# A change to a kernel

A Trainium2 kernel in Tile for eight cores. Each change is traced through the code before it is run; then its result is given, and at the end why.

## The inputs

From the reference program:

~~~python
kernel_name = 'mk_seq_preln_d1_jaxref_r2_58f5d5'
~~~

The reference program's inputs, by name, type and shape, before any split over the cores:

~~~text
L0_attn_hidden_states: bfloat16 [4, 1024, 1024]
L0_attn_Wq: bfloat16 [1024, 1024]
L0_attn_bq: bfloat16 [1024]
L0_attn_Wk: bfloat16 [1024, 1024]
L0_attn_bk: bfloat16 [1024]
L0_attn_Wv: bfloat16 [1024, 1024]
L0_attn_bv: bfloat16 [1024]
L0_ffn_weight: bfloat16 [1024, 1024]
L0_ffn_scale_weight: bfloat16 [1024]
L0_ffn_bias: bfloat16 [1024]
~~~

## The kernel

This version passes the check below.

~~~python
import concourse.bass as bass
from concourse import mybir
from concourse.masks import make_identity
from concourse.libnrt import (
    PhysicalAddress,
    get_dma_mask_from_physical,
    logical_to_physical_core_id,
)
F32 = mybir.dt.float32
BF = mybir.dt.bfloat16
ALU = mybir.AluOpType
ACT = mybir.ActivationFunctionType
AX = mybir.AxisListType
GROUP = [list(range(8))]
HEADS = ("core_b", "hbm")
def input_shard_spec():
    return {
        "L0_attn_hidden_states": ("core_a", HEADS, None),
        "L0_attn_Wq": (None, HEADS),
        "L0_attn_Wk": (None, HEADS),
        "L0_attn_Wv": (None, HEADS),
        "L0_attn_bq": (HEADS,),
        "L0_attn_bk": (HEADS,),
    }
def kernel(tc, ins, outs):
    nc = tc.nc
    x = ins["L0_attn_hidden_states"]
    out = outs[0]
    P = 128
    with (
        tc.sbuf_pool(name="const", bufs=1) as cp,
        tc.sbuf_pool(name="work", bufs=1) as wp,
        tc.sbuf_pool(name="stream", bufs=3) as sp,
        tc.psum_pool(name="psum", bufs=2) as pp,
        tc.tile_pool(name="dram", bufs=1, space=bass.MemoryType.DRAM) as dp,
    ):
        def ps(tag, shape, dt, bufs):
            return pp.tile(shape, dt, name=tag, tag=tag, bufs=bufs)
        ident = cp.tile([P, P], BF, name="ident")
        make_identity(nc, ident[:])
        strip = cp.tile([P, 64], BF, name="strip")
        nc.vector.memset(strip[:], 0.0)
        for s in range(2):
            nc.vector.memset(strip[64 * s : 64 * s + 64, 31 + s : 32 + s], 1.0)
        pfx = cp.tile([32, 32], BF, name="pfx")
        nc.vector.memset(pfx[:], 0.0)
        for c in (8, 16, 24):
            nc.vector.tensor_tensor(pfx[:, c:32], pfx[:, c:32], ident[0:32, 0 : 32 - c], op=ALU.add)
        forced = cp.tile([32, 256], F32, name="forced")
        nc.vector.memset(forced[:], 0.0)
        nc.vector.memset(forced[:, 255:256], 1.0)
        nc.vector.memset(forced[0:24, 255:256], 0.0)
        nc.vector.memset(forced[0:8, 0:1], 1.0)
        iota1 = cp.tile([P, 64], BF, name="iota1")
        nc.gpsimd.iota(iota1[:], pattern=[[1, 64]], base=1, channel_multiplier=0,
                       allow_small_or_imprecise_dtypes=True)
        mhalf = cp.tile([P, 8], F32, name="mhalf")
        nc.vector.memset(mhalf[:], -0.5)
        W = {}
        for k in "qkv":
            W[k] = cp.tile([P, 8, 256], BF, name="w" + k)
        def load_w(k):
            nc.scalar.dma_start(out=W[k][:], in_=ins["L0_attn_W" + k].rearrange("(a p) c -> p a c", p=P))
        xo = [[cp.tile([P, 1024], BF, name=f"xo{p}{t}") for t in range(2)] for p in range(2)]
        for p in range(2):
            for t in range(2):
                nc.sync.dma_start(out=xo[p][t][:], in_=x[p, t * P : (t + 1) * P, :])
        load_w("q")
        brow = cp.tile([P, 2, 2], BF, name="brow")
        with nc.allow_non_contiguous_dma(reason="small bias columns"):
            nc.scalar.dma_start(out=brow[:, 0, :], in_=ins["L0_attn_bq"].rearrange("(m p) -> p m", p=P))
            nc.scalar.dma_start(out=brow[:, 1, :], in_=ins["L0_attn_bk"].rearrange("(m p) -> p m", p=P))
        bcol = cp.tile([P, 2, 2], F32, name="bcol")
        nc.vector.tensor_copy(bcol[:], brow[:])
        load_w("k")
        load_w("v")
        bvb = cp.tile([P, 1024], BF, name="bvb")
        fbb = cp.tile([P, 1024], BF, name="fbb")
        scl_b = cp.tile([P, 8], BF, name="scl_b")
        scl = cp.tile([P, 8], F32, name="scl")
        def layer_norm(src, dst):
            st = sp.tile([P, 2, 6], F32, name="st")
            for c in range(2):
                nc.vector.bn_stats(st[:, c, :], src[:, c * 512 : (c + 1) * 512])
            mv = sp.tile([P, 2], F32, name="mv")
            nc.vector.bn_aggr(mv[:], st[:])
            rs2 = sp.tile([P, 1], F32, name="rs2")
            nc.vector.tensor_scalar(mv[:, 1:2], mv[:, 1:2], 1e-5, None, op0=ALU.add)
            nc.gpsimd.tensor_tensor(rs2[:], mv[:, 1:2], mhalf[:, 0:1], op=ALU.pow)
            nc.vector.tensor_scalar(dst, src, mv[:, 0:1], rs2[:, 0:1], op0=ALU.subtract, op1=ALU.mult)
        def transpose8(src, dst3, eng):
            tp = ps("tp", [P, 8, P], BF, 2)
            for a in range(8):
                nc.tensor.transpose(tp[:, a, :], src[:, a * P : (a + 1) * P], ident[:])
            if eng == 0:
                nc.vector.tensor_copy(dst3, tp[:])
            else:
                nc.scalar.copy(dst3, tp[:])
        pts = [cp.tile([P, 8, 256], BF, name=f"pt{i}") for i in range(2)]
        for t in pts:
            nc.gpsimd.memset(t[64:128, 0, 0:128], 0.0)
            nc.gpsimd.memset(t[0:64, 0, 128:256], 0.0)
        QK = sp.tile([P, 8, 1024], BF, name="QK", tag="big", bufs=3)
        QA = QK[0:65, 0:4, :]
        KA = QK[0:65, 4:8, :]
        nc.gpsimd.memset(KA[64:65, :, :], 1.0)
        VAs = [cp.tile([P, 8, 4, 65], BF, name=f"VA{i}") for i in range(2)]
        for t in VAs:
            nc.gpsimd.memset(t[:, :, :, 64:65], 1.0)
        gblk = [cp.tile([P, P], BF, name=f"gblk{i}") for i in range(2)]
        for t in gblk:
            nc.gpsimd.memset(t[:], 0.0)
        def vkeys(j):
            return slice(j * P - 64, j * P + 64)
        def big(name):
            return sp.tile([P, 8, 1024], BF, name=name, tag="big", bufs=3)
        xnT = [None, None]
        QT = [wp.tile([P, 2, 1024], BF, name=f"QT{i}") for i in range(2)]
        KT = [wp.tile([P, 2, 1024], BF, name=f"KT{i}") for i in range(2)]
        ul = [wp.tile([P, 8, 256], BF, name=f"ul{i}") for i in range(2)]
        q2s = [None, None]
        nmx = [wp.tile([P, 4, 8], BF, name=f"nmx{i}") for i in range(2)]
        def group(arm):
            root = arm.logical - arm.logical % 4
            return arm.logical % 4, [logical_to_physical_core_id(root + d) for d in range(4)]
        def ports(src, dst):
            return get_dma_mask_from_physical(src, dst)
        def spread(sem, dst, pieces, acquire):
            for arm in tc.SwitchCoreId([mybir.EngineType.Pool], n=128):
                r, peers = group(arm)
                me = int(arm) % 128
                for d in range(4):
                    pa = PhysicalAddress.from_phys(peers[d])
                    tcc.remote_dma(dst(r), pieces(d), remote_sem=sem, pid=pa.pnc, routing_id=pa.rid,
                                   dma_engine_mask=ports(me, peers[d]))
                tcc.wait_inc(sem, sum(bin(ports(q, me)).count("1") for q in peers), acquire=[acquire])
        xns = {}
        def ln_own(p, t):
            xn = sp.tile([P, 1024], BF, name="xn", tag="xn", bufs=2)
            layer_norm(xo[p][t][:], xn[:])
            xns[p, t] = xn
        def share_x(p, t):
            stg = sp.tile([P, 8, P], BF, name="stg", tag="stg", bufs=2)
            transpose8(xns[p, t][:], stg[:], 1)
            spread(xsem[2 * p + t], lambda r: xnT[p][:, 2 * r + t, :, :], lambda d: stg[:], xnT[p][:])
        def proj(p, k, bi, dst, halves=(0, 1)):
            for n in halves:
                for m in range(2):
                    acc = ps("mm", [P, 512], F32, 2)
                    for a in range(8):
                        nc.tensor.matmul(acc[:].rearrange("p (b q) -> p b q", q=P), W[k][:, a, m * P : (m + 1) * P],
                                         xnT[p][:, 4 * n : 4 * n + 4, a, :], start=a == 0, stop=a == 7)
                    d = slice(n * 512, (n + 1) * 512)
                    nc.scalar.activation(dst[:, m, d], acc[:], ACT.Identity, bias=bcol[:, bi, m : m + 1])
                    if k == "q":
                        nc.scalar.activation(q2s[p][:, m, d], acc[:], ACT.Square, bias=bcol[:, bi, m : m + 1])
                    yield
        def alloc_q2(p):
            q2s[p] = sp.tile([P, 2, 1024], BF, name="q2", tag="t4", bufs=3)
        def do_q(p, halves=(0, 1)):
            return proj(p, "q", 0, QT[p], halves)
        def qa(p):
            for s in range(2):
                nc.sync.dma_start(out=QA[0:64, s::2, :], in_=QT[p][64 * s : 64 * s + 64, :, :])
        def do_k(p):
            return proj(p, "k", 1, KT[p])
        def ka(p):
            for s in range(2):
                nc.sync.dma_start(out=KA[0:64, s::2, :], in_=KT[p][64 * s : 64 * s + 64, :, :])
        def do_v(p):
            for j in range(8):
                acc = ps("mm", [P, 512], F32, 2)
                for a in range(8):
                    for s in range(2):
                        blk = (7 * s if j == 0 else j - 1 + s)
                        lo = 64 * s if j == 0 else 64 - 64 * s
                        nc.tensor.matmul(acc[64 * s : 64 * s + 64, 0:256], xnT[p][:, blk, a, lo : lo + 64],
                                         W["v"][:, a, :], start=a == 0, stop=a == 7)
                nc.scalar.copy(VAs[p][:, j, :, 0:64], acc[:, 0:256].rearrange("p (h d) -> p h d", d=64))
                yield
        def pass1(p):
            for m in range(2):
                for i in range(4):
                    accs = [ps("sc", [P, 512], F32, 2), ps("gs", [P, 512], F32, 2)]
                    for bb in range(2):
                        b = 2 * i + bb
                        for s in range(2):
                            q = QT[p][64 * s : 64 * s + 64, m, b * P : (b + 1) * P]
                            o = accs[s][:, bb * 256 : (bb + 1) * 256]
                            kk = KT[p][64 * s : 64 * s + 64, m, :]
                            if b == 0:
                                nc.tensor.matmul(o[:, 64:256], q, kk[:, 0:192], start=True, stop=True)
                                nc.tensor.matmul(o[:, 0:64], q, kk[:, 0:64], start=True, stop=True)
                            elif b == 7:
                                nc.tensor.matmul(o[:, 0:192], q, kk[:, 832:1024], start=True, stop=True)
                                nc.tensor.matmul(o[:, 192:256], q, kk[:, 960:1024], start=True, stop=True)
                            else:
                                nc.tensor.matmul(o, q, kk[:, b * P - 64 : b * P + 192], start=True, stop=True)
                    for s in range(2):
                        nc.vector.tensor_reduce(nmx[p][:, 2 * m + s, 2 * i : 2 * i + 2],
                                                accs[s][:].rearrange("p (b k) -> p b k", k=256),
                                                axis=AX.X, op=ALU.max, negate=True)
                    yield
                maxrow(p, m)
        def maxrow(p, m):
            tpm = ps("tp", [P, 8, P], BF, 2)
            nc.tensor.transpose(tpm[0:16, 0, :], nmx[p][:, 2 * m : 2 * m + 2, :].rearrange("p h b -> p (h b)"),
                                ident[:])
            nmT = sp.tile([16, P], BF, name="nmT", bufs=4)
            nc.vector.tensor_copy(nmT[:], tpm[0:16, 0, :])
            nmTs[p, m] = nmT
        nmTs = {}
        def put_max(p):
            for m in range(2):
                nc.sync.dma_start(out=QA[64:65, 2 * m : 2 * m + 2, :].rearrange("o h (b q) -> o (h b) q", q=P),
                                  in_=nmTs[p, m][:])
        def pass2(p):
            VA = VAs[p]
            for h in range(4):
                pt = pts[h % 2]
                for i in range(4):
                    acc = ps("sc", [P, 512], F32, 2)
                    for jj in range(2):
                        j = 2 * i + jj
                        o = acc[:, jj * 256 : (jj + 1) * 256]
                        if j == 0:
                            for s in range(2):
                                nc.tensor.matmul(o[64 * s : 64 * s + 64, s * P : (s + 1) * P],
                                                 KA[:, h, 960 * s : 960 * s + 64], QA[:, h, 896 * s : 896 * s + P],
                                                 start=True, stop=True)
                        else:
                            nc.tensor.matmul(o, KA[:, h, vkeys(j)], QA[:, h, (j - 1) * P : (j + 1) * P],
                                             start=True, stop=True)
                    if i == 0:
                        nc.scalar.activation(pt[0:64, 0, 0:128], acc[0:64, 0:128], ACT.Exp, scale=0.125)
                        nc.scalar.activation(pt[64:128, 0, 128:256], acc[64:128, 128:256], ACT.Exp, scale=0.125)
                        nc.scalar.activation(pt[:, 1, :], acc[:, 256:512], ACT.Exp, scale=0.125)
                    else:
                        nc.scalar.activation(pt[:, 2 * i : 2 * i + 2, :].rearrange("p a k -> p (a k)"), acc[:],
                                             ACT.Exp, scale=0.125)
                    if i % 2:
                        yield
                for i in range(2):
                    pvb = ps("mm", [P, 512], F32, 2)
                    pv = pvb[:, 0:260].rearrange("p (b d) -> p b d", d=65)
                    for bb in range(4):
                        b = 4 * i + bb
                        nc.tensor.matmul(pv[:, bb, :], pt[:, b, (0 if b == 0 else 128) : (128 if b == 0 else 256)],
                                         VA[:, b, h, :], start=True, stop=False)
                        j = (b + 1) % 8
                        hs = 128 if b == 7 else 0
                        nc.tensor.matmul(pv[:, bb, :], pt[:, j, hs : hs + 128], VA[:, j, h, :], start=False, stop=True)
                    rv = sp.tile([P, 4, 1], F32, name="rv")
                    nc.vector.reciprocal(rv[:], pv[:, :, 64:65])
                    nc.vector.tensor_tensor(rv[:], rv[:], nmk[:, p, 4 * i : 4 * i + 4, h], op=ALU.mult)
                    nc.vector.tensor_tensor(ul[p][:, 4 * i : 4 * i + 4, h * 64 : h * 64 + 64], pv[:, :, 0:64],
                                            rv[:].to_broadcast([P, 4, 64]), op=ALU.mult)
                    yield
        def norms():
            n2 = wp.tile([32, 256], F32, name="n2")
            acc = ps("mm", [P, 512], F32, 2)
            k = 0
            for p in range(2):
                for m in range(2):
                    for c in range(4):
                        o = 8 * c + 4 * p + 2 * m
                        nc.tensor.matmul(acc[0:32, 0:256], strip[:, 31 - o : 63 - o],
                                         q2s[p][:, m, c * 256 : (c + 1) * 256], start=k == 0, stop=k == 15)
                        k += 1
            nc.scalar.copy(n2[:], acc[0:32, 0:256])
            return n2
        cdram = dp.tile([32, 64], F32, name="cdram")
        rkT = wp.tile([P, 2, 8, 4, 1], BF, name="rkT")
        nmk = wp.tile([P, 2, 8, 4, 1], F32, name="nmk")
        def topk(n2):
            nw = [wp.tile([32, 256], F32, name=f"nw{i}") for i in range(2)]
            def rounds(src, dst):
                for r in range(8):
                    nc.vector.max(dst[:, r * 8 : r * 8 + 8], src[:])
                    if r < 7:
                        nc.vector.match_replace(nw[r % 2][:], dst[:, r * 8 : r * 8 + 8], src[:], -1.0)
                        src = nw[r % 2]
                    yield
            c64 = wp.tile([32, 64], F32, name="c64")
            yield from rounds(n2, c64)
            nc.sync.dma_start(out=cdram[:], in_=c64[:])
            cand = wp.tile([32, 256], F32, name="cand")
            for c in range(4):
                (nc.sync if c % 2 else nc.scalar).dma_start(
                    out=cand[8 * c : 8 * c + 8, :].rearrange("r (c k) -> r c k", k=64),
                    in_=cdram[:].rearrange("(c r) k -> r c k", r=8))
            for _ in range(9):
                yield
            m8 = wp.tile([32, 64], F32, name="m8")
            yield from rounds(cand, m8)
            mask = nw[0]
            nc.vector.scalar_tensor_tensor(mask[:], n2[:], m8[:, 61:62], forced[:], op0=ALU.is_ge, op1=ALU.max)
            rank = nw[1]
            nc.vector.tensor_tensor_scan(rank[:], mask[:], mask[:], 0.0, op0=ALU.add, op1=ALU.max)
            cnt = wp.tile([32, 1], BF, name="cnt")
            nc.vector.tensor_copy(cnt[:], rank[:, 255:256])
            acc = ps("mm", [P, 512], F32, 2)
            nc.tensor.matmul(acc[0:32, 0:1], pfx[:], cnt[:], start=True, stop=True)
            off = wp.tile([32, 1], F32, name="off")
            nc.vector.tensor_copy(off[:], acc[0:32, 0:1])
            nc.vector.scalar_tensor_tensor(rank[:], rank[:], off[:, 0:1], mask[:], op0=ALU.add, op1=ALU.mult)
            rk = wp.tile([32, 256], BF, name="rk")
            nc.vector.scalar_tensor_tensor(rk[:], rank[:], 64.0, rank[:], op0=ALU.is_le, op1=ALU.mult)
            tpr = ps("tp", [P, 8, P], BF, 2)
            for f in range(2):
                nc.tensor.transpose(tpr[:, f, 0:32], rk[:, f * P : (f + 1) * P], ident[0:32, 0:32])
            for p in range(2):
                nc.vector.tensor_copy(rkT[:, p, :, :, 0].rearrange("q (c f) h -> q f c h", f=2),
                                      tpr[:, 0:2, 0:32].rearrange("q f (c u h) -> q u f c h", u=2, h=4)[:, p])
            nc.vector.tensor_scalar(nmk[:], rkT[:], 0.0, None, op0=ALU.is_equal)
            yield
        Ss = [wp.tile([P, 8, 4, 64], BF, name=f"S{p}") for p in range(2)]
        def onehot(p):
            for b in range(8):
                nc.vector.tensor_tensor(Ss[p][:, b], rkT[:, p, b].to_broadcast([P, 4, 64]),
                                        iota1[:].unsqueeze(1).to_broadcast([P, 4, 64]), op=ALU.is_equal)
        STs = {}
        def qtok(p, m):
            tpq = ps("tp", [P, 8, P], BF, 2)
            for b in range(8):
                nc.tensor.transpose(tpq[:, b, :], QT[p][:, m, b * P : (b + 1) * P], ident[:])
            Qk = sp.tile([P, 8, P], BF, name="Qk", bufs=4)
            nc.scalar.copy(Qk[:], tpq[:])
            Qks[p, m] = Qk
            yield
        Qks = {}
        def global_a(p, m):
            S = Ss[p]
            Qk = Qks[p, m]
            qg = ps("mm", [P, 512], F32, 2)
            for b in range(8):
                nc.tensor.matmul(qg[:, 0:128], Qk[:, b, :],
                                 S[:, b, 2 * m : 2 * m + 2, :].rearrange("p h g -> p (h g)"),
                                 start=b == 0, stop=b == 7)
            QgT = sp.tile([P, 64], BF, name="QgT", bufs=2)
            for s in range(2):
                nc.vector.tensor_copy(QgT[64 * s : 64 * s + 64, :], qg[64 * s : 64 * s + 64, 64 * s : 64 * s + 64])
            yield
            gm = sp.tile([P, 2], F32, name="gm", bufs=2)
            accs = []
            for n in range(2):
                acc = ps("gs", [P, 512], F32, 2)
                accs.append(acc)
                for s in range(2):
                    hp = slice(64 * s, 64 * s + 64)
                    nc.tensor.matmul(acc[hp, :], QgT[hp, :], KT[p][hp, m, n * 512 : (n + 1) * 512],
                                     start=True, stop=True)
                nc.vector.tensor_reduce(gm[:, n : n + 1], acc[:], axis=AX.X, op=ALU.max)
            gn = sp.tile([P, 1], F32, name="gn", bufs=2)
            nc.vector.tensor_scalar(gn[:], gm[:, 0:1], gm[:, 1:2], -0.125, op0=ALU.max, op1=ALU.mult)
            yield
            tps = ps("tp", [P, 8, P], BF, 2)
            for b in range(8):
                nc.tensor.transpose(tps[:, b, :], S[:, b, 2 * m : 2 * m + 2, :].rearrange("p h g -> p (h g)"),
                                    ident[:])
            ST = sp.tile([P, 8, P], BF, name="ST", bufs=4)
            nc.scalar.copy(ST[:], tps[:])
            yield
            Pg = sp.tile([P, 1024], BF, name="Pg", bufs=2)
            gs = sp.tile([P, 2], F32, name="gs", bufs=2)
            for n in range(2):
                nc.scalar.activation(Pg[:, n * 512 : (n + 1) * 512], accs[n][:], ACT.Exp, bias=gn[:, 0:1],
                                     scale=0.125, accum_out=gs[:, n : n + 1])
            gt = sp.tile([P, 1], F32, name="gt", bufs=2)
            nc.vector.tensor_tensor(gt[:], gs[:, 0:1], gs[:, 1:2], op=ALU.add)
            gr = sp.tile([P, 1], F32, name="gr", bufs=2)
            nc.vector.reciprocal(gr[:], gt[:])
            yield
            tpg = ps("tp", [P, 8, P], BF, 2)
            for j in range(8):
                if j == 0:
                    for s in range(2):
                        nc.tensor.transpose(tpg[64 * s : 64 * s + 64, 0, :], Pg[:, 960 * s : 960 * s + 64], ident[:])
                else:
                    nc.tensor.transpose(tpg[:, j, :], Pg[:, vkeys(j)], ident[:])
            PgT = sp.tile([P, 8, P], BF, name="PgT", bufs=2)
            nc.vector.tensor_copy(PgT[:], tpg[:])
            yield
            gc = ps("mm", [P, 512], F32, 2)
            for j in range(8):
                nc.tensor.matmul(gc[:, 0:128].rearrange("p (h d) -> p h d", d=64), PgT[:, j, :],
                                 VAs[p][:, j, 2 * m : 2 * m + 2, 0:64], start=j == 0, stop=j == 7)
            gb2 = gblk2[p][m]
            for s in range(2):
                hp = slice(64 * s, 64 * s + 64)
                nc.vector.tensor_scalar(gb2[hp, hp], gc[hp, hp], gr[hp, :], None, op0=ALU.mult)
            STs[p, m] = (ST, gb2)
            yield
        gblk2 = [gblk, [cp.tile([P, P], BF, name=f"gblkb{i}") for i in range(2)]]
        for t in gblk2[1]:
            nc.gpsimd.memset(t[:], 0.0)
        xbv = xo
        def addb():
            for p in range(2):
                for t in range(2):
                    nc.gpsimd.tensor_tensor(xbv[p][t][:], xo[p][t][:], bvb[:], op=ALU.add)
                    yield
        def combine(p):
            snd = sp.tile([P, 8, 256], BF, name="snd", tag="snd", bufs=1)
            for m in range(2):
                for i in range(2):
                    bs = slice(4 * i, 4 * i + 4)
                    ST, gb2 = STs[p, m]
                    sc = ps("mm", [P, 512], F32, 2)
                    for bb in range(4):
                        nc.tensor.matmul(sc[:, bb * P : (bb + 1) * P], ST[:, 4 * i + bb, :], gb2[:],
                                         start=True, stop=True)
                    nc.vector.tensor_tensor(snd[:, bs, m * P : (m + 1) * P],
                                            sc[:].rearrange("p (b f) -> p b f", f=P),
                                            ul[p][:, bs, m * P : (m + 1) * P], op=ALU.add)
            spread(csem[p], lambda r: rcv[p][:, r, :, :], lambda d: snd[:, 2 * d : 2 * d + 2, :], rcv[p][:])
        def prep_w():
            for o in range(8):
                wn = sp.tile([P, 1024], BF, name="wn", tag="wn", bufs=2)
                nc.scalar.dma_start(out=wn[:], in_=ins["L0_ffn_weight"][o * P : (o + 1) * P, :])
                nc.gpsimd.tensor_scalar(wn[:], wn[:], scl[:, o : o + 1], 0.0, op0=ALU.mult, op1=ALU.add)
                transpose8(wn[:], wT[:, :, o * P : (o + 1) * P], 1)
                yield
        def ffn_in(p):
            out_ = []
            for j in range(2):
                x1t = sp.tile([P, 1024], BF, name="x1t", bufs=2)
                x1 = x1t[:]
                nc.vector.tensor_tensor(x1t[:].rearrange("p (r f) -> p r f", r=4), rcv[p][:, :, j, :],
                                        xbv[p][j][:].rearrange("p (r f) -> p r f", r=4), op=ALU.add)
                xn2 = sp.tile([P, 1024], BF, name="xn2", bufs=2)
                layer_norm(x1, xn2[:])
                out_.append((x1, xn2))
            xb = []
            for j in range(2):
                x1b = sp.tile([P, 1024], F32, name="x1b", tag="t4", bufs=3)
                nc.gpsimd.tensor_tensor(x1b[:], out_[j][0], fbb[:], op=ALU.add)
                xb.append(x1b)
            ffst[p] = (out_, xb)
        ffst = {}
        obs = {}
        def ffn_tile(p, j):
            out_, xb = ffst[p]
            x2T = sp.tile([P, 8, P], BF, name="x2T", bufs=2)
            transpose8(out_[j][1][:], x2T[:], 1)
            yield
            ob = sp.tile([P, 2, 512], BF, name="ob", bufs=2)
            obs[p, j] = ob
            for hf in range(2):
                acc = ps("mm", [P, 512], F32, 2)
                hs = slice(hf * 512, (hf + 1) * 512)
                for a in range(8):
                    nc.tensor.matmul(acc[:], x2T[:, a, :], wT[:, a, hs], start=a == 0, stop=a == 7)
                nc.vector.tensor_tensor(ob[:, hf, :], acc[:], xb[j][:, hs], op=ALU.add)
                yield
        def send(p, j, hf):
            hs = slice(hf * 512, (hf + 1) * 512)
            k = 4 * p + 2 * j + hf
            for arm in tc.SwitchCoreId([mybir.EngineType.Pool, mybir.EngineType.SP], n=128):
                r = arm.logical % 8
                root = arm.logical - r
                dst = logical_to_physical_core_id(root)
                if r:
                    pa = PhysicalAddress.from_phys(dst)
                    tcc.remote_dma(land[k][r], obs[p, j][:, hf, :], remote_sem=osem[k], pid=pa.pnc,
                                   routing_id=pa.rid, dma_engine_mask=ports(int(arm) % 128, dst))
                else:
                    inc = sum(bin(ports(logical_to_physical_core_id(root + o), dst)).count("1") for o in range(1, 8))
                    nc.sync.dma_start(out=out[p][j * P : (j + 1) * P, hs], in_=obs[p, j][:, hf, :])
                    tcc.wait_inc(osem[k], inc, acquire=[land[k][:]])
                    for g in range(2):
                        o = out[2 * g + p].rearrange("(r u q) c -> u r q c", r=4, u=2)[j]
                        lo = 1 - g
                        nc.sync.dma_start(out=o[lo:, :, hs], in_=land[k][4 * g + lo : 4 * g + 4])
        def outputs(p, chunked):
            for j in range(2):
                g = ffn_tile(p, j) if chunked else None
                for hf in range(2):
                    if chunked:
                        next(g)
                        if hf == 0:
                            next(g)
                    send(p, j, hf)
                if chunked:
                    for _ in g:
                        pass
        def run(*gens):
            gens = [iter(g) for g in gens]
            while gens:
                for g in list(gens):
                    if next(g, END) is END:
                        gens.remove(g)
        def chain(*gens):
            for g in gens:
                yield from g
        def call(f, *a):
            f(*a)
            yield
        def idle(n):
            for _ in range(n):
                yield
        END = object()
        def late_loads():
            with nc.allow_non_contiguous_dma(reason="scale columns"):
                nc.scalar.dma_start(out=scl_b[:], in_=ins["L0_ffn_scale_weight"].rearrange("(a p) -> p a", p=P))
            nc.scalar.dma_start(out=bvb[:], in_=ins["L0_attn_bv"][:].partition_broadcast(P))
            nc.scalar.dma_start(out=fbb[:], in_=ins["L0_ffn_bias"][:].partition_broadcast(P))
        rcv = [wp.tile([P, 4, 2, 256], BF, name=f"rcv{p}") for p in range(2)]
        land = [dp.tile([8, P, 512], BF, name=f"land{k}") for k in range(8)]
        for p in range(2):
            xnT[p] = sp.tile([P, 8, 8, P], BF, name=f"xnT{p}", tag="big", bufs=3)
        with (
            tc.manual_schedule(engines={mybir.EngineType.Pool, mybir.EngineType.SP}),
            tc.collective(replica_groups=GROUP, shared_outs=[t[:] for t in (*xnT, *rcv, *land)], sems=14,
                          alternate_barrier_sems=True) as tcc,
        ):
            xsem, csem, osem = tcc.sems[0:4], tcc.sems[4:6], tcc.sems[6:14]
            alloc_q2(0)
            alloc_q2(1)
            ln_own(0, 0)
            ln_own(0, 1)
            share_x(0, 0)
            ln_own(1, 0)
            share_x(0, 1)
            ln_own(1, 1)
            share_x(1, 0)
            share_x(1, 1)
            late_loads()
            run(do_q(0))
            qa(0)
            run(do_q(1))
            n2 = norms()
            nc.vector.tensor_copy(scl[:], scl_b[:])
            run(topk(n2), chain(do_k(0), call(ka, 0), do_v(0), do_k(1)), chain(idle(4), pass1(0), call(put_max, 0)),
                addb(), chain(idle(6), qtok(0, 0), qtok(0, 1), qtok(1, 0), qtok(1, 1)))
            wT = big("wT")
            onehot(0)
            run(global_a(0, 0), chain(pass2(0)), chain(idle(2), global_a(0, 1)), chain(do_v(1), prep_w()))
            combine(0)
            qa(1)
            ka(1)
            run(pass1(1))
            put_max(1)
            onehot(1)
            run(global_a(1, 0), pass2(1), chain(idle(2), global_a(1, 1)),
                chain(idle(2), call(ffn_in, 0), ffn_tile(0, 0), ffn_tile(0, 1)))
            outputs(0, False)
            combine(1)
            ffn_in(1)
            outputs(1, True)
~~~

## The check

Each version is built for the chip and then run in the instruction-level simulator with its race detector on. The run must end, and the outputs must be finite and agree with the reference within bounds. A version can fail by a data race, a semaphore race, a deadlock, NaN or inf, wrong values, a read of memory that it has not written, or a refusal by the build. The simulator fills memory that was never written with NaN and refuses most reads of bytes that still belong to an earlier tile. Tile gives a tile its slot at its first write; tiles of one tag take their slots in the order in which the code first writes them, while other ready work may be reordered; a deadlock over slots is found when the kernel is built. The race detector takes semaphore waits and drains, with what follows from them, as order. Queue order serves between TensorE's matmuls and transposes, except in the row-tile case below; on another engine it does not order a compute instruction's write after an earlier compute instruction's read, whatever the distance. It also counts as data races, when nothing orders them, two engines on one PSUM bank and 32-partition quadrant, reads included; two matmuls from different row tiles of one tiling mode into one bank and quadrant; and two Pool instructions in which different Q7 cores both read or both write the same 16 partitions, the cores being counted from each operand's start partition. A wait on an engine's compute instruction covers its earlier compute instructions. Most reads of SBUF or PSUM bytes last written under another tensor's name are refused, padding included.

## Change 1, to the kernel above

~~~diff
--- before.py
+++ after.py
@@ -43,35 +43,26 @@
         for s in range(2):
             nc.vector.memset(strip[64 * s : 64 * s + 64, 31 + s : 32 + s], 1.0)
         pfx = cp.tile([32, 32], BF, name="pfx")
-        nc.vector.memset(pfx[:], 0.0)
-        for c in (8, 16, 24):
-            nc.vector.tensor_tensor(pfx[:, c:32], pfx[:, c:32], ident[0:32, 0 : 32 - c], op=ALU.add)
         forced = cp.tile([32, 256], F32, name="forced")
-        nc.vector.memset(forced[:], 0.0)
-        nc.vector.memset(forced[:, 255:256], 1.0)
-        nc.vector.memset(forced[0:24, 255:256], 0.0)
-        nc.vector.memset(forced[0:8, 0:1], 1.0)
         iota1 = cp.tile([P, 64], BF, name="iota1")
-        nc.gpsimd.iota(iota1[:], pattern=[[1, 64]], base=1, channel_multiplier=0,
-                       allow_small_or_imprecise_dtypes=True)
         mhalf = cp.tile([P, 8], F32, name="mhalf")
         nc.vector.memset(mhalf[:], -0.5)
         W = {}
         for k in "qkv":
             W[k] = cp.tile([P, 8, 256], BF, name="w" + k)
         def load_w(k):
-            nc.scalar.dma_start(out=W[k][:], in_=ins["L0_attn_W" + k].rearrange("(a p) c -> p a c", p=P))
+            (nc.sync if k == "q" else nc.scalar).dma_start(out=W[k][:], in_=ins["L0_attn_W" + k].rearrange("(a p) c -> p a c", p=P))
         xo = [[cp.tile([P, 1024], BF, name=f"xo{p}{t}") for t in range(2)] for p in range(2)]
         for p in range(2):
             for t in range(2):
                 nc.sync.dma_start(out=xo[p][t][:], in_=x[p, t * P : (t + 1) * P, :])
-        load_w("q")
+            if p == 0:
+                load_w("q")
         brow = cp.tile([P, 2, 2], BF, name="brow")
         with nc.allow_non_contiguous_dma(reason="small bias columns"):
             nc.scalar.dma_start(out=brow[:, 0, :], in_=ins["L0_attn_bq"].rearrange("(m p) -> p m", p=P))
             nc.scalar.dma_start(out=brow[:, 1, :], in_=ins["L0_attn_bk"].rearrange("(m p) -> p m", p=P))
         bcol = cp.tile([P, 2, 2], F32, name="bcol")
-        nc.vector.tensor_copy(bcol[:], brow[:])
         load_w("k")
         load_w("v")
         bvb = cp.tile([P, 1024], BF, name="bvb")
@@ -97,24 +88,16 @@
             else:
                 nc.scalar.copy(dst3, tp[:])
         pts = [cp.tile([P, 8, 256], BF, name=f"pt{i}") for i in range(2)]
-        for t in pts:
-            nc.gpsimd.memset(t[64:128, 0, 0:128], 0.0)
-            nc.gpsimd.memset(t[0:64, 0, 128:256], 0.0)
-        QK = sp.tile([P, 8, 1024], BF, name="QK", tag="big", bufs=3)
+        QK = sp.tile([P, 8, 1024], BF, name="QK", tag="QK", bufs=1)
         QA = QK[0:65, 0:4, :]
         KA = QK[0:65, 4:8, :]
-        nc.gpsimd.memset(KA[64:65, :, :], 1.0)
         VAs = [cp.tile([P, 8, 4, 65], BF, name=f"VA{i}") for i in range(2)]
-        for t in VAs:
-            nc.gpsimd.memset(t[:, :, :, 64:65], 1.0)
         gblk = [cp.tile([P, P], BF, name=f"gblk{i}") for i in range(2)]
-        for t in gblk:
-            nc.gpsimd.memset(t[:], 0.0)
         def vkeys(j):
             return slice(j * P - 64, j * P + 64)
         def big(name):
             return sp.tile([P, 8, 1024], BF, name=name, tag="big", bufs=3)
-        xnT = [None, None]
+        xnT = {}
         QT = [wp.tile([P, 2, 1024], BF, name=f"QT{i}") for i in range(2)]
         KT = [wp.tile([P, 2, 1024], BF, name=f"KT{i}") for i in range(2)]
         ul = [wp.tile([P, 8, 256], BF, name=f"ul{i}") for i in range(2)]
@@ -142,14 +125,16 @@
         def share_x(p, t):
             stg = sp.tile([P, 8, P], BF, name="stg", tag="stg", bufs=2)
             transpose8(xns[p, t][:], stg[:], 1)
-            spread(xsem[2 * p + t], lambda r: xnT[p][:, 2 * r + t, :, :], lambda d: stg[:], xnT[p][:])
+            spread(xsem[2 * p + t], lambda r: xnT[p, t][:, r, :, :], lambda d: stg[:], xnT[p, t][:])
         def proj(p, k, bi, dst, halves=(0, 1)):
             for n in halves:
                 for m in range(2):
                     acc = ps("mm", [P, 512], F32, 2)
-                    for a in range(8):
-                        nc.tensor.matmul(acc[:].rearrange("p (b q) -> p b q", q=P), W[k][:, a, m * P : (m + 1) * P],
-                                         xnT[p][:, 4 * n : 4 * n + 4, a, :], start=a == 0, stop=a == 7)
+                    accv = acc[:].rearrange("p (r t q) -> p t r q", r=2, t=2)
+                    for t in range(2):
+                        for a in range(8):
+                            nc.tensor.matmul(accv[:, t], W[k][:, a, m * P : (m + 1) * P],
+                                             xnT[p, t][:, 2 * n : 2 * n + 2, a, :], start=a == 0, stop=a == 7)
                     d = slice(n * 512, (n + 1) * 512)
                     nc.scalar.activation(dst[:, m, d], acc[:], ACT.Identity, bias=bcol[:, bi, m : m + 1])
                     if k == "q":
@@ -159,14 +144,14 @@
             q2s[p] = sp.tile([P, 2, 1024], BF, name="q2", tag="t4", bufs=3)
         def do_q(p, halves=(0, 1)):
             return proj(p, "q", 0, QT[p], halves)
-        def qa(p):
+        def qa(p, m):
             for s in range(2):
-                nc.sync.dma_start(out=QA[0:64, s::2, :], in_=QT[p][64 * s : 64 * s + 64, :, :])
+                nc.sync.dma_start(out=QA[0:64, 2 * m + s, :], in_=QT[p][64 * s : 64 * s + 64, m, :])
         def do_k(p):
             return proj(p, "k", 1, KT[p])
-        def ka(p):
+        def ka(p, m):
             for s in range(2):
-                nc.sync.dma_start(out=KA[0:64, s::2, :], in_=KT[p][64 * s : 64 * s + 64, :, :])
+                nc.sync.dma_start(out=KA[0:64, 2 * m + s, :], in_=KT[p][64 * s : 64 * s + 64, m, :])
         def do_v(p):
             for j in range(8):
                 acc = ps("mm", [P, 512], F32, 2)
@@ -174,7 +159,7 @@
                     for s in range(2):
                         blk = (7 * s if j == 0 else j - 1 + s)
                         lo = 64 * s if j == 0 else 64 - 64 * s
-                        nc.tensor.matmul(acc[64 * s : 64 * s + 64, 0:256], xnT[p][:, blk, a, lo : lo + 64],
+                        nc.tensor.matmul(acc[64 * s : 64 * s + 64, 0:256], xnT[p, blk % 2][:, blk // 2, a, lo : lo + 64],
                                          W["v"][:, a, :], start=a == 0, stop=a == 7)
                 nc.scalar.copy(VAs[p][:, j, :, 0:64], acc[:, 0:256].rearrange("p (h d) -> p h d", d=64))
                 yield
@@ -210,13 +195,16 @@
             nc.vector.tensor_copy(nmT[:], tpm[0:16, 0, :])
             nmTs[p, m] = nmT
         nmTs = {}
-        def put_max(p):
-            for m in range(2):
-                nc.sync.dma_start(out=QA[64:65, 2 * m : 2 * m + 2, :].rearrange("o h (b q) -> o (h b) q", q=P),
-                                  in_=nmTs[p, m][:])
+        def put_max(p, m):
+            nc.sync.dma_start(out=QA[64:65, 2 * m : 2 * m + 2, :].rearrange("o h (b q) -> o (h b) q", q=P),
+                              in_=nmTs[p, m][:])
         def pass2(p):
             VA = VAs[p]
             for h in range(4):
+                if p == 1 and h % 2 == 0:
+                    ka(1, h // 2)
+                    qa(1, h // 2)
+                    put_max(1, h // 2)
                 pt = pts[h % 2]
                 for i in range(4):
                     acc = ps("sc", [P, 512], F32, 2)
@@ -392,8 +380,6 @@
             STs[p, m] = (ST, gb2)
             yield
         gblk2 = [gblk, [cp.tile([P, P], BF, name=f"gblkb{i}") for i in range(2)]]
-        for t in gblk2[1]:
-            nc.gpsimd.memset(t[:], 0.0)
         xbv = xo
         def addb():
             for p in range(2):
@@ -414,12 +400,17 @@
                                             sc[:].rearrange("p (b f) -> p b f", f=P),
                                             ul[p][:, bs, m * P : (m + 1) * P], op=ALU.add)
             spread(csem[p], lambda r: rcv[p][:, r, :, :], lambda d: snd[:, 2 * d : 2 * d + 2, :], rcv[p][:])
+        wT = []
         def prep_w():
             for o in range(8):
                 wn = sp.tile([P, 1024], BF, name="wn", tag="wn", bufs=2)
                 nc.scalar.dma_start(out=wn[:], in_=ins["L0_ffn_weight"][o * P : (o + 1) * P, :])
                 nc.gpsimd.tensor_scalar(wn[:], wn[:], scl[:, o : o + 1], 0.0, op0=ALU.mult, op1=ALU.add)
-                transpose8(wn[:], wT[:, :, o * P : (o + 1) * P], 1)
+                tp = ps("tp", [P, 8, P], BF, 2)
+                for a in range(8):
+                    nc.tensor.transpose(tp[:, a, :], wn[:, a * P : (a + 1) * P], ident[:])
+                for i in range(2):
+                    nc.scalar.copy(wT[i][:, :, o * P : (o + 1) * P], tp[:, 4 * i : 4 * i + 4, :])
                 yield
         def ffn_in(p):
             out_ = []
@@ -450,7 +441,7 @@
                 acc = ps("mm", [P, 512], F32, 2)
                 hs = slice(hf * 512, (hf + 1) * 512)
                 for a in range(8):
-                    nc.tensor.matmul(acc[:], x2T[:, a, :], wT[:, a, hs], start=a == 0, stop=a == 7)
+                    nc.tensor.matmul(acc[:], x2T[:, a, :], wT[a // 4][:, a % 4, hs], start=a == 0, stop=a == 7)
                 nc.vector.tensor_tensor(ob[:, hf, :], acc[:], xb[j][:, hs], op=ALU.add)
                 yield
         def send(p, j, hf):
@@ -508,39 +499,61 @@
         rcv = [wp.tile([P, 4, 2, 256], BF, name=f"rcv{p}") for p in range(2)]
         land = [dp.tile([8, P, 512], BF, name=f"land{k}") for k in range(8)]
         for p in range(2):
-            xnT[p] = sp.tile([P, 8, 8, P], BF, name=f"xnT{p}", tag="big", bufs=3)
+            for t in range(2):
+                xnT[p, t] = sp.tile([P, 4, 8, P], BF, name=f"xnT{p}{t}", tag="xnT", bufs=4)
+        def setup():
+            nc.vector.memset(pfx[:], 0.0)
+            for c in (8, 16, 24):
+                nc.vector.tensor_tensor(pfx[:, c:32], pfx[:, c:32], ident[0:32, 0 : 32 - c], op=ALU.add)
+            nc.vector.memset(forced[:], 0.0)
+            nc.vector.memset(forced[:, 255:256], 1.0)
+            nc.vector.memset(forced[0:24, 255:256], 0.0)
+            nc.vector.memset(forced[0:8, 0:1], 1.0)
+            nc.gpsimd.iota(iota1[:], pattern=[[1, 64]], base=1, channel_multiplier=0,
+                           allow_small_or_imprecise_dtypes=True)
+            nc.vector.tensor_copy(bcol[:], brow[:])
+            for t in pts:
+                nc.gpsimd.memset(t[64:128, 0, 0:128], 0.0)
+                nc.gpsimd.memset(t[0:64, 0, 128:256], 0.0)
+            nc.gpsimd.memset(KA[64:65, :, :], 1.0)
+            for t in VAs:
+                nc.gpsimd.memset(t[:, :, :, 64:65], 1.0)
+            for t in gblk:
+                nc.gpsimd.memset(t[:], 0.0)
+            for t in gblk2[1]:
+                nc.gpsimd.memset(t[:], 0.0)
         with (
             tc.manual_schedule(engines={mybir.EngineType.Pool, mybir.EngineType.SP}),
-            tc.collective(replica_groups=GROUP, shared_outs=[t[:] for t in (*xnT, *rcv, *land)], sems=14,
+            tc.collective(replica_groups=GROUP, shared_outs=[t[:] for t in (*xnT.values(), *rcv, *land)], sems=14,
                           alternate_barrier_sems=True) as tcc,
         ):
             xsem, csem, osem = tcc.sems[0:4], tcc.sems[4:6], tcc.sems[6:14]
             alloc_q2(0)
             alloc_q2(1)
-            ln_own(0, 0)
-            ln_own(0, 1)
-            share_x(0, 0)
-            ln_own(1, 0)
-            share_x(0, 1)
-            ln_own(1, 1)
-            share_x(1, 0)
-            share_x(1, 1)
+            with tc.manual_schedule(engines={mybir.EngineType.DVE, mybir.EngineType.PE, mybir.EngineType.Activation}):
+                ln_own(0, 0)
+                ln_own(0, 1)
+                share_x(0, 0)
+                ln_own(1, 0)
+                share_x(0, 1)
+                ln_own(1, 1)
+                share_x(1, 0)
+                share_x(1, 1)
+            setup()
             late_loads()
             run(do_q(0))
-            qa(0)
+            for m in range(2):
+                qa(0, m)
             run(do_q(1))
             n2 = norms()
             nc.vector.tensor_copy(scl[:], scl_b[:])
-            run(topk(n2), chain(do_k(0), call(ka, 0), do_v(0), do_k(1)), chain(idle(4), pass1(0), call(put_max, 0)),
+            run(topk(n2), chain(do_k(0), call(ka, 0, 0), call(ka, 0, 1), do_v(0), do_k(1)),
+                chain(idle(4), pass1(0), call(put_max, 0, 0), call(put_max, 0, 1), pass1(1)),
                 addb(), chain(idle(6), qtok(0, 0), qtok(0, 1), qtok(1, 0), qtok(1, 1)))
-            wT = big("wT")
+            wT.extend(sp.tile([P, 4, 1024], BF, name=f"wT{i}", tag="xnT", bufs=4) for i in range(2))
             onehot(0)
             run(global_a(0, 0), chain(pass2(0)), chain(idle(2), global_a(0, 1)), chain(do_v(1), prep_w()))
             combine(0)
-            qa(1)
-            ka(1)
-            run(pass1(1))
-            put_max(1)
             onehot(1)
             run(global_a(1, 0), pass2(1), chain(idle(2), global_a(1, 1)),
                 chain(idle(2), call(ffn_in, 0), ffn_tile(0, 0), ffn_tile(0, 1)))
~~~

### Trace

1. Diff in order.
- Fills of `pfx`, `forced`, `iota1`, `bcol`, `pts`, `KA[64:65]`, `VAs`, `gblk` and `gblk2[1]` move into `setup()`. It is called after the four `share_x`.
- `load_w("q")` goes to the sync queue, between the two `xo` pairs.
- `QK` leaves tag "big" for its own tag. `xnT` becomes four `[P,4,8,P]` tiles of tag "xnT", bufs=4.
- `proj` runs two groups per bank, t=0 and t=1. `do_v` indexes `xnT[p, blk % 2][:, blk // 2]`.
- `qa`, `ka` and `put_max` are split by `m`. For p=1 they move inside `pass2`.
- `wT` becomes two `[P,4,1024]` tiles in tag "xnT". `prep_w` and `ffn_tile` index them.
- The share phase is nested in a manual schedule of DVE, PE and Activation.
- `pass1(1)` moves into the `topk` run, behind `put_max` of p=0.

2. Setup moves. Does any reader precede the fill? `bcol` is first read in `do_q(0)`, traced after `setup()`. `pfx`, `forced` and `iota1` are read in `topk` and `onehot`. The `KA` row, `pts`, `VAs` ones and `gblk` are read from `pass2` or `global_a` on. `gblk2` is bound before `setup` is called, and `ident` and `strip` stay in place. `mhalf`, which `layer_norm` needs, also stays. Every fill is traced before its reader.

3. Space. Before, "big" held 3 × 16 KiB = 48 KiB. After, `QK` holds 16 KiB and tag "xnT" holds 4 × 8 KiB = 32 KiB, again 48 KiB. No growth. `big` is no longer called, so its tag takes no slot.

4. `xnT` indexing. Block number is 2r + t. In `share_x`, slot r of `xnT[p, t]` receives block 2r+t, as `2 * r + t` did. In `proj`, half n covers blocks 4n to 4n+3, so r is 2n and 2n+1; `accv[:, t]` has shape [P,2,128], matching `xnT[p, t][:, 2n:2n+2, a, :]`. For `do_v`, j=0, s=1 gives blk 7, tile 1, slot 3; j=4, s=0 gives blk 3, tile 1, slot 1. Both name the same token block as before.

5. Two groups in one bank. Does `start` at t=1 destroy t=0? The Trainium skill's PSUM page says `first_mm` clears bits over the whole 2 KiB bank, not data. Group t=0 has had all eight matmuls by then and t=1 uses disjoint columns, so its sums stay and t=1 overwrites its own. The interleaved columns are fine.

6. `wT` reuse. The two tiles are the fifth and sixth of tag "xnT", and they take the slots released first, those of `xnT[0,0]` and `xnT[0,1]`. Their last readers are in `do_v(0)`, inside the earlier run. First writes come from `prep_w` after `do_v(1)`. Each half holds a = 4i to 4i+3, and `wT[a // 4][:, a % 4, hs]` reads it so. `prep_w` writes all eight column blocks; the traced order against `ffn_tile` in the next run is safe.

7. Per-head `ka`, `qa`, `put_max`. Head index 2m+s matches the stepped `s::2` form. For p=1, h=0 loads heads 0 and 1, h=2 loads heads 2 and 3, each before its use. `nmTs[1, m]` exists if `pass1(1)` has run, which it has by then. Row 64 of `KA` keeps its ones. WAR against `pass2(0)` is a traced dependency.

8. `pass1(1)` in the run: are its inputs written when it is traced? `run` advances each generator once per round, in list order: `topk`, the `do_k` chain, the `pass1` chain, `addb`, `qtok`. Tile derives dependencies from this traced order.

Rounds of the `do_k` chain: `do_k(0)` yields 4 times, rounds 1–4. `call(ka, 0, 0)` is round 5, `call(ka, 0, 1)` round 6. `do_v(0)` yields 8 times, rounds 7–14. `do_k(1)` takes rounds 15–18, with (n,m) = (0,0), (0,1), (1,0), (1,1), because `for n in halves:` is the outer loop.

Rounds of the `pass1` chain: `idle(4)` is 1–4. `pass1(0)` has 2 × 4 yields, rounds 5–12. In round 13 `maxrow(0, 1)` runs and `put_max(0, 0)` follows; round 14 is `put_max(0, 1)`. `pass1(1)` starts in round 15.

9. Round 15: `do_k(1)` writes `KT[1][:, 0, 0:512]`, then `pass1(1)` at m=0, i=0 reads columns 0:192 and, for b=1, 64:320. Covered.

Round 16: `do_k(1)` writes `KT[1][:, 1, 0:512]`. `pass1(1)` at m=0, i=1 has b=2 and b=3. The line `kk[:, b * P - 64 : b * P + 192]` gives 192:448 and 320:576. Columns 512:576 of m=0 are written only by (n=1, m=0), in round 17. The read is traced first, so the only edge that follows is the later write waiting for the earlier read.

Could earlier writes cover those bytes? `KT` comes from `wp` with bufs=1 under its own name, and only `proj(p, "k", …)` writes it. `do_k(1)` appears nowhere else. Nothing covers them.

Round 17: i=2 reads up to 832 after (1,0) is traced, so it is fine. Round 18: i=3 is fine. m=1 runs in rounds 19–22, after (1,1). The hole is exactly b=3, m=0, both s, 64 columns each.

10. Correctness of the p=0 counterpart: `pass1(0)` starts in round 5, after all four `do_k(0)` pieces. The old `pass1(1)` ran after the whole run had ended, so the removed placement carried the order that is now missing.

11. What the machine sees: a matmul whose moving operand includes 64 never-written columns on partitions 0–63 (and 64–127 for s=1). The simulator holds NaN there. The scores from those columns are among what `tensor_reduce` reads, and its result in `nmx[1]` goes on to `Exp`.

12. Remaining places. `load_w("q")` on sync only changes its queue; its consumers are tracked. The nested manual schedule keeps the code's order, in which each `ln_own` precedes its `share_x`. How nested schedules combine is not printed.

13. Weighing. Indexing, bank use, slots and moved fills hold. The certain fault is that `pass1(1)` reads `KT[1][:, 0, 512:576]` one round before `do_k(1)` writes it, on every schedule, since the traced order forces the read first. It should be met as a read of never-written memory; NaN from the same bytes is the nearest alternative naming.

Verdict before the run: it reads memory that it has not written, or goes out of bounds (chance of passing: 4 in 100).

### Result

The version read memory that it had not written, or went out of bounds.

~~~text
concourse.bass_interp.WorkerFailure: Worker process crashed during simulation: 1 (exit code 1), 2 (exit code 1), 3 (exit code 1), 4 (exit code 1), 5 (exit code 1), 6 (exit code 1), 7 (exit code 1), 8 (exit code 1)
Worker 1 raised RuntimeError: Attempt to read data for sbuf tensor KT1_154 (id: 35) accessed memory that's partially uninitialized
(The other workers' errors are in this exception's `raised`, and on stderr.)
~~~

## Trying a fix

Steps 8, 9 and 11 found this fault. The message's `KT1_154` is `KT[1]`, its "partially uninitialized" part being columns 512:576 at m=0. A repair must trace `do_k(1)`'s (1, 0) piece before `pass1(1)` at i=1; one idle round before `pass1(1)` supplies that and keeps the overlap.

~~~diff
--- before.py
+++ after.py
@@ -549,5 +549,5 @@
             nc.vector.tensor_copy(scl[:], scl_b[:])
             run(topk(n2), chain(do_k(0), call(ka, 0, 0), call(ka, 0, 1), do_v(0), do_k(1)),
-                chain(idle(4), pass1(0), call(put_max, 0, 0), call(put_max, 0, 1), pass1(1)),
+                chain(idle(4), pass1(0), call(put_max, 0, 0), call(put_max, 0, 1), idle(1), pass1(1)),
                 addb(), chain(idle(6), qtok(0, 0), qtok(0, 1), qtok(1, 0), qtok(1, 1)))
             wT.extend(sp.tile([P, 4, 1024], BF, name=f"wT{i}", tag="xnT", bufs=4) for i in range(2))
~~~

With the idle round, i=0 falls in round 16 and needs columns below 320; i=1 falls in round 17, after the (1, 0) piece in that round. The m=1 reads start in round 20, after (1, 1) in round 18. No tile or slot count changes. What remains is a fault that the early read hid, for instance in the nested manual schedule or the reused `xnT` slots; neither shows one in the code, so passing is likely. Chance of passing: 82 in 100.

The patched version passed the check.

The pass confirms that one idle round is enough for every read of `KT[1]` in `pass1(1)` to follow its write; it does not show which columns the message meant, and the patched version was not run on a chip. The patch cures the fault. It gives up one round: `pass1(1)` starts in 16, still beside the last three pieces of `do_k(1)`, in rounds 16 to 18. Making `idle(4)` before `pass1(0)` an `idle(5)` would shift it equally, and `pass1(0)` with it (not run).

## Why change 1 failed

The rule is the check's: a version can fail by a read of memory that it has not written. Tile takes its order from the traced code, so a read traced before the write can only hold that write back. Before the change, `run(pass1(1))` stood after the whole run that held `do_k(1)`.

A chip would multiply whatever bytes lie there (not run). The shift in `nmx[1]` cancels in the normalisation unless it is NaN or extreme.

The trace in hindsight. The cause named is the real one, decided by steps 8 and 9. One slip elsewhere: step 12 says `load_w("q")` on sync "only changes its queue"; it also moves to between the two `xo` pairs, as step 1 had noted, without effect here. The result settles step 13's doubt about whether the unwritten read or NaN is reported: the read. Step 12's nested schedules rested on lines not printed; the patched version keeps them, along with the split `xnT`, the two groups per bank and the `wT` reuse, and passes with all of them together.

To carry over. When a generator is moved into a round-robin run beside the one that writes its input, count the rounds of both and compare each trip's slice, window overhang included, with what has been written by that round; within one round the order of the list decides.
